# A change to a kernel

A Trainium2 kernel in raw Bass for eight cores. Each change is traced through the code before it is run; then its result is given, and at the end why.

## The inputs

From the reference program:

~~~python
kernel_name = 'mk_seq_preln_d1_jaxref_2048_bbc73f'
def setup_inputs(seed: int = 0):
    np.random.seed(seed)
    _w = jnp.asarray
    def _L0_attn_setup():
        import jax, jax.numpy as jnp
        import numpy as np
        B, T, D_IN, D_OUT = (2, 2048, 2048, 2048)
        N_HEADS, N_KV_HEADS = (32, 8)
        HEAD_DIM = D_OUT // N_HEADS
        N_REP = N_HEADS // N_KV_HEADS
        ROPE_BASE = 10000.0
        def _rope_freqs(head_dim, length, base=ROPE_BASE):
            theta = 1.0 / base ** (jnp.arange(0, head_dim, 2, dtype=jnp.float32) / head_dim)
            pos = jnp.arange(length, dtype=jnp.float32)
            freqs = jnp.outer(pos, theta)
            return (jnp.cos(freqs), jnp.sin(freqs))
        def _apply_rope(x, cos, sin):
            half = x.shape[-1] // 2
            x1, x2 = (x[..., :half], x[..., half:])
            c = cos[None, None, :, :]
            s = sin[None, None, :, :]
            return jnp.concatenate([x1 * c - x2 * s, x2 * c + x1 * s], axis=-1)
        key = jax.random.key(seed)
        ks = jax.random.split(key, 5)
        scale = 1.0 / np.sqrt(D_IN)
        return {'x': jax.random.normal(ks[0], (B, T, D_IN), dtype=jnp.float32), 'Wq': jax.random.normal(ks[1], (D_IN, D_OUT), dtype=jnp.float32) * scale, 'Wk': jax.random.normal(ks[2], (D_IN, N_KV_HEADS * HEAD_DIM), dtype=jnp.float32) * scale, 'Wv': jax.random.normal(ks[3], (D_IN, N_KV_HEADS * HEAD_DIM), dtype=jnp.float32) * scale, 'Wo': jax.random.normal(ks[4], (D_OUT, D_OUT), dtype=jnp.float32) * scale}
    _L0_attn_in = _L0_attn_setup()
    def _L0_ffn_setup():
        import jax, jax.numpy as jnp
        import numpy as np
        SEQ, BS, D, F, E = (1024, 2, 2048, 2048, 8)
        key = jax.random.key(seed)
        ks = jax.random.split(key, 8)
        s = 0.02
        return {'hidden_states': jax.random.normal(ks[0], (SEQ, BS, D), jnp.float32), 'router_w': jax.random.normal(ks[1], (D, E), jnp.float32) * s, 'gate_w': jax.random.normal(ks[2], (E, D, F), jnp.float32) * s, 'up_w': jax.random.normal(ks[3], (E, D, F), jnp.float32) * s, 'down_w': jax.random.normal(ks[4], (E, F, D), jnp.float32) * s, 'shared_gate_w': jax.random.normal(ks[5], (D, F), jnp.float32) * s, 'shared_up_w': jax.random.normal(ks[6], (D, F), jnp.float32) * s, 'shared_down_w': jax.random.normal(ks[7], (F, D), jnp.float32) * s}
    _L0_ffn_in = _L0_ffn_setup()
    _d = {
        "L0_attn_x": _L0_attn_in["x"],
        "L0_attn_Wq": _L0_attn_in["Wq"],
        "L0_attn_Wk": _L0_attn_in["Wk"],
        "L0_attn_Wv": _L0_attn_in["Wv"],
        "L0_attn_Wo": _L0_attn_in["Wo"],
        "L0_ffn_router_w": _L0_ffn_in["router_w"],
        "L0_ffn_gate_w": _L0_ffn_in["gate_w"],
        "L0_ffn_up_w": _L0_ffn_in["up_w"],
        "L0_ffn_down_w": _L0_ffn_in["down_w"],
        "L0_ffn_shared_gate_w": _L0_ffn_in["shared_gate_w"],
        "L0_ffn_shared_up_w": _L0_ffn_in["shared_up_w"],
        "L0_ffn_shared_down_w": _L0_ffn_in["shared_down_w"],
    }
    _x0 = _d["L0_attn_x"]
    _d["L0_attn_x"] = jax.random.normal(jax.random.fold_in(jax.random.key(seed), 1), (2, 4096, 2048), dtype=_x0.dtype)
    del _x0
    return _d
~~~

## The kernel

This version passes the check below. Parts that the changes do not touch are left out, as marked.

~~~python
import contextlib
import numpy as np
import ml_dtypes
import concourse.bass as bass
import concourse.mybir as mybir
from concourse.bass_utils import run_bass_kernel_spmd
F32 = mybir.dt.float32
BF16 = mybir.dt.bfloat16
AF = mybir.ActivationFunctionType
ALU = mybir.AluOpType
AX = mybir.AxisListType
BFNP = ml_dtypes.bfloat16
I32 = mybir.dt.int32
U8 = mybir.dt.uint8
D = 2048
T = 4096
NT = 1024
NDC = 16
NBLK = 8
BT = 512
NPAIR = 16
LAG = 3
NP = 6
KB = 1024
NE = 8
NSB = 15
NSL = NSB * 128
NC1 = 16
NC2 = 8
XLATE = 3
NU = 4
class Mem:
    def __init__(self, nc):
        def din(name, shape, dtype):
            return nc.dram_tensor(name, shape, dtype, kind="ExternalInput").ap()
        self.d_xbt = din("xbt", [D, T], F32)
        self.d_xot = din("xot", [D, NT], F32)
        self.d_wq = din("wq_l", [16, 128, 16, 128], F32)
        self.d_wk = din("wk_l", [128, 16, 512], F32)
        self.d_wv = din("wv_l", [128, 16, 512], F32)
        self.d_wo = din("wo_l", [4, 128, 16, 512], F32)
        self.d_rw = din("rw_l", [128, 128], F32)
        self.d_xtok = din("xtok", [NT, D], F32)
        self.d_wgu = din("wgu_l", [NE, NC1, 128, 4096], F32)
        self.d_wdn = din("wdn_l", [NE, NC2, 128, 4096], F32)
        self.d_sgu = din("sgu_l", [NC1, 128, 4096], F32)
        self.d_sdn = din("sdn_l", [NC2, 128, 4096], F32)
        self.d_id = din("identf", [128, 128], F32)
        self.d_idb = din("identb", [128, 128], BF16)
        self.d_ltri = din("ltri", [128, 128], BF16)
        self.d_tok = din("tokid", [128, 16], I32)
        self.d_rt = din("rotT", [128, 128], BF16)
        self.d_ck = din("crepk", [128, T], BF16)
        self.d_sk = din("srepk", [128, T], BF16)
        self.d_cq = din("crepq", [128, NT], BF16)
        self.d_sq = din("srepq", [128, NT], BF16)
        self.d_msk = din("cmask", [128, 64], BF16)
        self.d_cn = din("consts", [128, 40], F32)
        self.d_y = nc.dram_tensor("y", [NT, D], F32, kind="ExternalOutput").ap()
        def dram(name, shape, dtype):
            return nc.dram_tensor(name, shape, dtype, kind="Internal").ap()
        self.d_xln = dram("xln_dram", [NT, D], BF16)
        self.d_x1 = dram("x1_dram", [128, NC2 * 8 * 256], F32)
        self.d_res = dram("res_dram", [128, NC2 * 8 * 256], F32)
        self.d_slot = dram("slot_dram", [NSL, 2], I32)
        self.d_yc = [dram(f"yc_dram{c}", [NSL, 256], F32) for c in range(NC2)]
        base = (nc.sbuf_base + 31) // 32 * 32
        R0 = base
        R2 = R0 + 32 * KB
        R1 = R2 + 32 * KB
        R3 = R1 + 33 * KB
        R5 = R3 + 32 * KB
        RES = R5 + 13 * KB
        assert RES + 64 * KB <= nc.sbuf_base + nc.sbuf_bytes_remaining
        def at(name, shape, dtype, off):
            return nc.alloc_sbuf_tensor_at(name, shape, dtype, offset=off).ap()
        self.k_sb = at("k_sb", [128, 4 * T], BF16, R0)
        self.v_sb = at("v_sb", [128, 32 * 768], BF16, RES)
        self.xown = [at(f"xown{i}", [128, NDC * 512], BF16, R2 + 16 * KB * i) for i in range(2)]
        self.ctx_sb = at("ctx_sb", [128, NDC * NT], BF16, R3)
        cur = [R5]
        def r5(name, shape, dtype):
            off = (cur[0] + 31) // 32 * 32
            cur[0] = off + shape[1] * (2 if dtype == BF16 else 4)
            assert cur[0] <= R5 + 13 * KB
            return at(name, shape, dtype, off)
        self.consts = r5("consts_sb", [128, 40], F32)
        self.ident = r5("ident_sb", [128, 128], F32)
# ... lines 89 to 128 left out
        self.wo_sb = [at("wo_sb0", [128, NDC * 512], BF16, R2),
                      at("wo_sb1", [128, NDC * 512], BF16, R2 + 16 * KB),
                      at("wo_sb2", [128, NDC * 512], BF16, R0 + 16 * KB),
                      at("wo_sb3", [128, NDC * 512], BF16, RES + 48 * KB)]
        self.xt = [at(f"xt{i}", [128, D], F32, RES + 8 * KB * i) for i in range(3)]
        self.xln = [at(f"xln{i}", [128, D], BF16, W8 + 4 * KB * i) for i in range(2)]
        self.xlnT = at("xlnT", [128, NDC * NT], BF16, R1)
        SM = RES + 24 * KB
        self.bst = at("bst", [128, 24], F32, SM)
        self.mv = at("mv", [128, 2], F32, SM + 128)
        self.sd2 = at("sd2", [128, 1], F32, SM + 160)
        self.nmr = at("nmr", [128, 1], F32, SM + 192)
        self.w8 = at("w8", [128, 8], F32, SM + 224)
        self.mx8 = at("mx8", [128, 1], F32, SM + 256)
        self.cnt = at("cnt", [128, 64], F32, SM + 320)
        self.off = at("off", [128, 72], F32, SM + 640)
        self.nb = at("nb", [128, 8], F32, SM + 960)
        self.bs = at("bs", [128, 8], F32, SM + 1024)
        self.rk = at("rk", [128, 64], F32, SM + 1088)
        self.sl8 = at("sl8", [128, 8], F32, SM + 1408)
        self.ebf = at("ebf", [128, 16], F32, SM + 1472)
        self.places = at("places", [128, 64 * KB], U8, R0)
        self.ring = [self.places[:, 8 * KB * p:8 * KB * (p + 1)].bitcast(BF16) for p in range(8)]
        self.hsT = at("hsT", [128, NC1 * NT], BF16, R3)
        self.s1 = [at("s1_0", [128, 512], BF16, R1 + 32 * KB), r5("s1_1", [128, 512], BF16)]
        self.stg = [at(f"stg{i}", [128, 1024], F32, R1 + 4 * KB * i) for i in range(NU)]
        self.xsT = at("xsT", [128, NDC * NSL], BF16, RES)
        self.xrow = at("xrow", [128, D], BF16, RES + 60 * KB)
        self.hT = at("hT", [128, NC1 * NSL], BF16, R1)
        self.sl = [at(f"sl{i}", [128, 128], F32, W8 + 512 * i) for i in range(4)]
        self.h = [at(f"h{i}", [128, 128], BF16, W8 + 2 * KB + 256 * i) for i in range(4)]
        self.yst = [at(f"yst{i}", [128, 5 * 256], F32, RES + 5 * KB * i) for i in range(3)]
        self.yg = [at(f"yg{i}", [128, 8 * 256], F32, RES + 16 * KB + 8 * KB * i) for i in range(2)]
        self.rs = [at(f"rs{i}", [128, 8 * 256], F32, RES + 32 * KB + 8 * KB * i) for i in range(2)]
        with contextlib.ExitStack() as st:
            def ps(name, shape):
                return st.enter_context(nc.psum_tensor(name, shape, F32)).ap()
            self.ps_k = [ps(f"ps_k{i}", [128, 512]) for i in range(2)]
            self.ps_v = [ps(f"ps_v{i}", [128, 512]) for i in range(2)]
            self.ps_r = [ps(f"ps_r{i}", [128, 512]) for i in range(2)]
            self.ps_sum = ps("ps_sum", [128, 512])
            self.ps_ssq = ps("ps_ssq", [128, 512])
        with contextlib.ExitStack() as st:
            def ps(name, shape):
                return st.enter_context(nc.psum_tensor(name, shape, F32)).ap()
            self.ps_sc = [ps(f"ps_sc{i}", [128, 1024]) for i in range(2)]
            self.ps_ca = ps("ps_ca", [128, 512])
            self.ps_cb = ps("ps_cb", [128, 512])
            self.ps_q = [ps(f"ps_q{i}", [128, 512]) for i in range(2)]
        with contextlib.ExitStack() as st:
            def ps(name, shape, dtype=F32):
                return st.enter_context(nc.psum_tensor(name, shape, dtype)).ap()
            self.ps_w = [ps(f"ps_w{i}", [128, 512]) for i in range(4)]
            self.ps_t = [ps(f"ps_t{i}", [128, 1024], BF16) for i in range(2)]
            self.ps_l = [ps(f"ps_l{i}", [128, 512]) for i in range(2)]
class Sems:
    NAMES = (
        "cn id rt msk ck wk wv x0 x1 x2 init dch "
        "sm sq ssq xc var sd rc kp ka kr kt kd vp ve "
        "wq0 wq1 qp qa qr q34 sc ex mk av cev cs "
        "k2 zero zs wo0 wo1 wo2 wo3 xi0 xi1 xi2 wm xa st rt2 rs2 xl tt xt0 xt1 "
        "x1s0 x1s1 x1s2 xls0 xls1 lg lgr oh rkp scr slt slf eb rwl rwc sca slr xr "
        "si hh da ul0 ul1 ul2 ul3 us0 us1 us2 us3 "
        "rg0 rg1 rg2 rg3 rg4 rg5 rg6 rg7 bk es ev tt2 dmm hv ye ys0 ys1 ys2 "
        "ga0 ga1 rl0 rl1 fa yo0 yo1"
    ).split()
    def __init__(self, nc):
        self.at = {n: nc.alloc_semaphore("s_" + n) for n in self.NAMES}
    def __getitem__(self, name):
        return self.at[name]
def gp_program(e, m, S):
    for n in range(NBLK + 2):
        if n == 1:
            e.dma_start(out=m.wk_sb.rearrange("p (c m) -> p c m", c=NDC), in_=m.d_wk).then_inc(S["wk"], 16)
            e.dma_start(out=m.wv_sb.rearrange("p (c m) -> p c m", c=NDC), in_=m.d_wv).then_inc(S["wv"], 16)
        if n >= 3:
            e.wait_ge(S["vp"], 4 * (n - 2))
        src = m.d_xbt[:, n * BT:(n + 1) * BT] if n < NBLK else m.d_xot[:, (n - NBLK) * BT:(n - NBLK + 1) * BT]
        e.dma_start(out=m.xring[(n + 1) % 3].rearrange("p (c t) -> p c t", c=NDC),
                    in_=src.rearrange("(c p) t -> p c t", p=128)).then_inc(S[f"x{(n + 1) % 3}"], 16)
    e.dma_start(out=m.rw_sb, in_=m.d_rw).then_inc(S["rwl"], 16)
    e.wait_ge(S["vp"], 4 * NBLK)
    for pair in range(NPAIR):
        if pair >= 2:
            e.wait_ge(S["qp"], 2 * (pair - 1))
        e.dma_start(out=m.wqslab[pair % 2].rearrange("p (c m) -> p c m", c=NDC),
                    in_=m.d_wq[pair]).then_inc(S[f"wq{pair % 2}"], 16)
        if pair == 11:
            e.wait_ge(S["sc"], 48 * 8)
            load_wo(e, m, S, 2)
    e.wait_ge(S["qp"], 2 * NPAIR - 1)
    load_wo(e, m, S, 0)
    e.wait_ge(S["qp"], 2 * NPAIR)
    load_wo(e, m, S, 1)
    e.wait_ge(S["cs"], 2 * NPAIR)
    load_wo(e, m, S, 3)
    def shared(k):
        src = m.d_sgu[k] if k < NC1 else m.d_sdn[k - NC1]
        e.dma_start(out=m.ring[k % 8], in_=src).then_inc(S[f"rg{k % 8}"], 16)
    e.wait_ge(S["sc"], 48 * NPAIR)
    shared(0)
    shared(1)
    e.wait_ge(S["wm"], 32)
    for k in range(2, 8):
        shared(k)
    e.wait_ge(S["slt"], 1)
    e.wait_ge(S["scr"], 1)
    e.wait_ge(S["zs"], 16)
    for i in range(8):
        e.indirect_dma_start(m.d_slot, bass.IndirectOffsetOnAxis(ap=m.idx[:, i:i + 1], axis=0),
                             m.pair_sb[:, 2 * i:2 * i + 2], None).then_inc(S["sca"], 16)
    e.wait_ge(S["slr"], 16)
    e.wait_ge(S["xls0"], 64)
    e.wait_ge(S["xls1"], 64)
    for j in range(3):
        e.wait_ge(S[f"x1s{j}"], (48, 48, 32)[j])
    def rows(b):
        if b >= 1:
            e.wait_ge(S["tt"], 16 + 2 * b)
        e.indirect_dma_start(m.xrow, None, m.d_xln,
                             bass.IndirectOffsetOnAxis(ap=m.slot_sb[:, 2 * b:2 * b + 1], axis=0)
                             ).then_inc(S["xr"], 16)
    rows(0)
    for k in range(NC1):
        e.wait_ge(S["rwc"], 2 * (k + 1))
        shared(8 + k)
        if 1 <= k - XLATE + 1 < NSB:
            rows(k - XLATE + 1)
    for b in range(NC1 - XLATE + 1, NSB):
        rows(b)
    for cc in range(NC1 + NC2):
        for ex in range(NE):
            if cc == 0:
                e.wait_ge(S["dmm"], 8 * (ex + 1))
            else:
                e.wait_ge(S["bk"], NSB * (cc - 1) + ex + 8)
            src = m.d_wgu[ex, cc] if cc < NC1 else m.d_wdn[ex, cc - NC1]
            e.dma_start(out=m.ring[ex], in_=src).then_inc(S[f"rg{ex}"], 16)
        if cc > NC1:
            gather_rows(e, m, S, cc - NC1 - 1)
    gather_rows(e, m, S, NC2 - 1)
def load_wo(e, m, S, dc):
    e.dma_start(out=m.wo_sb[dc].rearrange("p (c n) -> p c n", c=NDC), in_=m.d_wo[dc]).then_inc(S[f"wo{dc}"], 16)
def gather_rows(e, m, S, c):
    for j in range(3):
        e.wait_ge(S[f"ys{j}"], 16 * (c + 1))
    if c >= 2:
        e.wait_ge(S[f"yo{c % 2}"], 16 * (c // 2))
    else:
        e.wait_ge(S["bk"], NSB * NC1)
    for i in range(8):
        e.indirect_dma_start(m.yg[c % 2][:, i * 256:(i + 1) * 256], None, m.d_yc[c],
                             bass.IndirectOffsetOnAxis(ap=m.idx[:, i:i + 1], axis=0)
                             ).then_inc(S[f"ga{c % 2}"], 16)
def sp_program(e, m, S):
    e.dma_start(out=m.consts, in_=m.d_cn).then_inc(S["cn"], 16)
    e.dma_start(out=m.ident, in_=m.d_id).then_inc(S["id"], 16)
    e.dma_start(out=m.rt_sb, in_=m.d_rt).then_inc(S["rt"], 16)
# ... lines 287 to 290 left out
    for n in range(NBLK + 2):
        if n >= 1:
            e.wait_ge(S["rc"], n)
        if n < NBLK:
            cs, sn = m.d_ck[:, n * BT:(n + 1) * BT], m.d_sk[:, n * BT:(n + 1) * BT]
        else:
            cs, sn = m.d_cq[:, (n - NBLK) * BT:(n - NBLK + 1) * BT], m.d_sq[:, (n - NBLK) * BT:(n - NBLK + 1) * BT]
        e.dma_start(out=m.ck_sb, in_=cs).then_inc(S["ck"], 16)
        e.dma_start(out=m.sk_sb, in_=sn).then_inc(S["ck"], 16)
    e.wait_ge(S["zero"], 1)
    e.dma_start(out=m.d_slot.rearrange("(b p) k -> p b k", p=128),
                in_=m.slot_sb.rearrange("p (b k) -> p b k", k=2)).then_inc(S["zs"], 16)
    e.wait_ge(S["av"], 48 * NPAIR)
    x1v = m.d_x1.rearrange("p (q i f) -> p q i f", q=NC2, i=8)
    def tile_in(i):
        e.dma_start(out=m.xt[i % 3], in_=m.d_xtok[i * 128:(i + 1) * 128, :]).then_inc(S[f"xi{i % 3}"], 16)
    for i in range(3):
        tile_in(i)
    for i in range(8):
        e.wait_ge(S["xa"], 4 * (i + 1))
        e.dma_start(out=x1v[:, :, i, :], in_=m.xt[i % 3].rearrange("p (q f) -> p q f", q=NC2)
                    ).then_inc(S[f"x1s{i % 3}"], 16)
        e.wait_ge(S["xl"], i + 1)
# ... lines 314 to 323 left out
    def half_in(u):
        e.dma_start(out=m.stg[u % NU], in_=m.d_x1[:, u * 1024:(u + 1) * 1024]).then_inc(S[f"ul{u % NU}"], 16)
# ... lines 326 to 333 left out
    for j in range(NU):
        e.wait_ge(S[f"us{j}"], 64)
    e.wait_ge(S["bk"], NSB * NC1)
    yv = m.d_y.rearrange("(i p) d -> p i d", p=128)
    def result(c):
        e.wait_ge(S["fa"], c + 1)
        e.dma_start(out=yv[:, :, c * 256:(c + 1) * 256], in_=m.yg[c % 2].rearrange("p (i f) -> p i f", i=8)
                    ).then_inc(S[f"yo{c % 2}"], 16)
    for c in range(NC2):
        if c >= 2:
            e.wait_ge(S["fa"], c - 1)
        e.dma_start(out=m.rs[c % 2], in_=m.d_res[:, c * 2048:(c + 1) * 2048]).then_inc(S[f"rl{c % 2}"], 16)
        for j in range(3):
            e.wait_ge(S["ye"], NSB * c + 5 * (j + 1))
            e.dma_start(out=m.d_yc[c].rearrange("(b p) f -> p b f", p=128)[:, 5 * j:5 * j + 5, :],
                        in_=m.yst[j].rearrange("p (b f) -> p b f", b=5)).then_inc(S[f"ys{j}"], 16)
        if c >= 1:
            result(c - 1)
    result(NC2 - 1)
    e.wait_ge(S["yo0"], 64)
    e.wait_ge(S["yo1"], 64)
def pe_program(e, m, S):
    def mm(out, lhsT, rhs, start, stop):
        return e.matmul(out, lhsT, rhs, start=start, stop=stop, skip_group_check=True)
    def sums(n):
        xb = m.xring[(n + 1) % 3]
        e.wait_ge(S[f"x{(n + 1) % 3}"], 16 * (n // 3 + 1))
        if n >= 1:
            e.wait_ge(S["xc"], n)
        for c in range(NDC):
            i = mm(m.ps_sum, m.ones_w, xb[:, c * BT:(c + 1) * BT], c == 0, c == NDC - 1)
        i.then_inc(S["sm"], 1)
    def squares(n):
        e.wait_ge(S["sq"], n + 1)
        if n >= 1:
            e.wait_ge(S["var"], n)
        for c in range(NDC):
            i = mm(m.ps_ssq, m.ones_w, m.xsq[:, c * BT:(c + 1) * BT], c == 0, c == NDC - 1)
        i.then_inc(S["ssq"], 1)
    def rotate(k):
        e.wait_ge(S["ka"], k + 1)
        if k >= 2:
            e.wait_ge(S["kt"], k - 1)
        mm(m.ps_r[k % 2], m.rt_sb, m.ka_t[k % 2], True, True).then_inc(S["kr"], 1)
    e.wait_ge(S["init"], 1)
    e.wait_ge(S["rt"], 16)
# ... lines 380 to 411 left out
    def q_part(pair, th, c):
        if c == 0:
            if th == 0:
                e.wait_ge(S[f"wq{pair % 2}"], 16 * (pair // 2 + 1))
            if pair >= 1:
                e.wait_ge(S["q34"], 2 * (pair - 1) + th + 1)
        i = mm(m.ps_q[th], m.wqslab[pair % 2][:, c * 128:(c + 1) * 128],
               m.xown[th][:, c * 512:(c + 1) * 512], c == 0, c == NDC - 1)
        if c == NDC - 1:
            i.then_inc(S["qp"], 1)
    def q_rotate(pair, th):
        e.wait_ge(S["qa"], 2 * pair + th + 1)
        mm(m.ps_q[th], m.rt_sb, m.qa, True, True).then_inc(S["qr"], 1)
    e.wait_ge(S["kd"], 4 * NBLK)
    e.wait_ge(S["ve"], 4 * NBLK)
# ... lines 427 to 432 left out
    for pair in range(NPAIR):
        kch = (3 - pair // 4) * T
        qs = m.qslot[pair % 2]
        for qb in range(2):
# ... lines 437 to 440 left out
            for g in range(nk + LAG):
                if g < nk:
                    lo = max(0, 32 * g - 512 * qb)
                    sc = m.ps_sc[n_sc % 2]
                    if n_sc >= 2:
                        e.wait_ge(S["ex"], n_sc - 1)
                    mm(sc[:, lo:512], m.k_sb[0:64, kch + g * 128: kch + (g + 1) * 128],
                       qs[0:64, qb * 512 + lo:(qb + 1) * 512], True, True)
                    mm(sc[:, 512 + lo:1024], m.k_sb[64:128, kch + g * 128: kch + (g + 1) * 128],
                       qs[64:128, qb * 512 + lo:(qb + 1) * 512], True, True).then_inc(S["sc"], 1)
                    n_sc += 1
                a = g - LAG
                if a >= 0:
                    lo = max(0, 32 * a - 512 * qb)
                    P = m.pslot[(first + a) % NP]
# ... lines 456 to 458 left out
                    else:
                        e.wait_ge(S["ex"], first + a + 1)
                    if a == 0 and blk >= 1:
                        e.wait_ge(S["cev"], blk)
                    v0 = a * 768 + (pair // 4) * 192
                    mm(m.ps_ca[:, lo:512], m.v_sb[:, v0:v0 + 128], P[:, lo:512], a == 0, a == nk - 1)
                    mm(m.ps_cb[:, lo:512], m.v_sb[:, v0 + 64:v0 + 192], P[:, 512 + lo:1024],
                       a == 0, a == nk - 1).then_inc(S["av"], 1)
                if pair + 1 < NPAIR:
                    if g < 16:
                        q_part(pair + 1, qb, g)
                    if qb == 1 and g == 4:
                        q_rotate(pair + 1, 0)
                    if qb == 1 and g == 20:
                        q_rotate(pair + 1, 1)
    def turn(k, src, group):
        if k >= 2:
            e.wait_ge(S[f"xt{k % 2}"], k // 2)
        for j in range(8):
            c = 8 * group + j
            t = e.transpose(m.ps_t[k % 2][:, j * 128:(j + 1) * 128], src[:, c * 128:(c + 1) * 128], m.identb)
        t.then_inc(S["tt"], 1)
    def turn_tile(i):
        e.wait_ge(S["xl"], i + 1)
        turn(2 * i, m.xln[i % 2], 0)
        turn(2 * i + 1, m.xln[i % 2], 1)
    def route_tile(i):
        for j in range(2):
            e.wait_ge(S[f"xt{j}"], i + 1)
        if i >= 2:
            e.wait_ge(S["lgr"], i - 1)
        for c in range(NDC):
            t = mm(m.ps_l[i % 2][:, 0:8], m.xlnT[:, c * NT + i * 128: c * NT + (i + 1) * 128],
                   m.rw_sb[:, c * 8:(c + 1) * 8], c == 0, c == NDC - 1)
        t.then_inc(S["lg"], 1)
    e.wait_ge(S["cs"], 2 * NPAIR)
    e.wait_ge(S["k2"], 48)
    for i in range(8):
        for dc in range(4):
            if i == 0:
                e.wait_ge(S[f"wo{dc}"], 16)
            else:
                e.wait_ge(S["xa"], 4 * (i - 1) + dc + 1)
            for c in range(NPAIR):
                t = mm(m.ps_w[dc], m.ctx_sb[:, c * NT + i * 128: c * NT + (i + 1) * 128],
                       m.wo_sb[dc][:, c * 512:(c + 1) * 512], c == 0, c == NPAIR - 1)
            t.then_inc(S["wm"], 1)
        if i >= 1:
            turn_tile(i - 1)
# ... lines 508 to 514 left out
    e.wait_ge(S["oh"], 8)
    mm(m.ps_l[0][:, 0:64], m.ltri, m.ohot, True, True)
    mm(m.ps_l[1][:, 0:64], m.ones_w, m.ohot, True, True).then_inc(S["rkp"], 1)
    def turn_rows(b):
        e.wait_ge(S["xr"], 16 * (b + 1))
        turn(16 + 2 * b, m.xrow, 0)
        turn(17 + 2 * b, m.xrow, 1)
    for k in range(NC1):
        e.wait_ge(S[f"rg{k % 8}"], 16 * (k // 8 + 1))
        w = m.ring[k % 8]
        for th in range(2):
            n = 2 * k + th
            if n >= 2:
                e.wait_ge(S["si"], n - 1)
            else:
                e.wait_ge(S["xa"], 32)
            for c in range(NDC):
                t = mm(m.ps_w[th], w[:, c * 256:c * 256 + 128],
                       m.xlnT[:, c * NT + th * 512: c * NT + (th + 1) * 512], c == 0, c == NDC - 1)
            if n >= 2:
                e.wait_ge(S["hh"], n - 1)
            for c in range(NDC):
                t = mm(m.ps_w[2 + th], w[:, c * 256 + 128:c * 256 + 256],
                       m.xlnT[:, c * NT + th * 512: c * NT + (th + 1) * 512], c == 0, c == NDC - 1)
            t.then_inc(S["rwc"], 1)
        if k >= XLATE:
            turn_rows(k - XLATE)
    e.wait_ge(S["hh"], 2 * NC1)
    for q in range(NC2):
        k = NC1 + q
        e.wait_ge(S[f"rg{k % 8}"], 16 * (k // 8 + 1))
        w = m.ring[k % 8]
        for i in range(8):
            n = 8 * q + i
            if n >= 4:
                e.wait_ge(S["da"], n - 3)
            for f in range(NC1):
                t = mm(m.ps_w[n % 4][:, 0:256], m.hsT[:, f * NT + i * 128: f * NT + (i + 1) * 128],
                       w[:, f * 256:(f + 1) * 256], f == 0, f == NC1 - 1)
            t.then_inc(S["dmm"], 1)
        if NC1 + q - XLATE < NSB:
            turn_rows(NC1 + q - XLATE)
    e.wait_ge(S["eb"], 1)
    place = []
    for b in range(NSB):
        r = e.alloc_register(f"place{b}")
        e.reg_load(r, m.eblk[0:1, b:b + 1])
        place.append(r)
    def block(n, b, rows):
        with e.register(f"at{n}") as r:
            e.reg_mov(r, place[b])
            v = e.snap(r, donate=True, min_val=0, max_val=7 * 16)
            start = e.lower_val(v * 512)
            for c in range(16):
                step = v * 512 + c * 512
                w = m.places[:, bass.ds(step, 512)].bitcast(BF16)
                t = mm(m.ps_w[n % 4][:, 0:256], rows[:, c * NSL + b * 128: c * NSL + (b + 1) * 128], w,
                       c == 0, c == 15)
                e.free_register(bass.RegisterHandle(name=t.ins.ins[0].regref, engine=mybir.EngineType.PE))
                if c > 0:
                    e.free_register(e.lower_val(step))
            e.free_register(start)
        t.then_inc(S["bk"], 1)
    def turn_h(n):
        c, b = n // NSB, n % NSB
        g = 4 * c + b // 4
        if b % 4 == 0:
            if g >= 2:
                e.wait_ge(S["hv"], g - 1)
        e.wait_ge(S["ev"], n + 1)
        t = e.transpose(m.ps_t[g % 2][:, (b % 4) * 128:(b % 4 + 1) * 128], m.h[n % 4], m.identb)
        t.then_inc(S["tt2"], 1)
    e.wait_ge(S["xt0"], 8 + NSB)
    e.wait_ge(S["xt1"], 8 + NSB)
    e.wait_ge(S["da"], 64)
    for cc in range(NC1 + NC2):
        if cc == NC1:
            turn_h(NSB * NC1 - 2)
            turn_h(NSB * NC1 - 1)
            e.wait_ge(S["hv"], 4 * NC1)
        for b in range(NSB):
            n = NSB * cc + b
            if b < NE:
                e.wait_ge(S[f"rg{b}"], 16 * (4 + cc))
            if cc < NC1:
                if n >= 4:
                    e.wait_ge(S["ev"], n - 3)
                block(n, b, m.xsT)
                if n >= 2:
                    turn_h(n - 2)
            else:
                k = n - NSB * NC1
                if k >= 4:
                    e.wait_ge(S["ye"], k - 3)
                block(n, b, m.hT)
def act_program(e, m, S):
    eps = m.consts[0:1, 2:3]
    def squares(n):
        e.wait_ge(S[f"x{(n + 1) % 3}"], 16 * (n // 3 + 1))
        if n >= 1:
            e.wait_ge(S["ssq"], n)
        e.activation(m.xsq, m.xring[(n + 1) % 3], AF.Square).then_inc(S["sq"], 1)
    def root(n):
        e.wait_ge(S["var"], n + 1)
        e.activation(m.rstd, m.rstd, AF.Sqrt, bias=m.consts[:, 2:3]).then_inc(S["sd"], 1)
# ... lines 620 to 639 left out
    def q_copy(pair, th):
        e.wait_ge(S["qp"], 2 * pair + th + 1)
        if 2 * pair + th >= 1:
            e.wait_ge(S["q34"], 2 * pair + th)
        e.copy(m.qa, m.ps_q[th]).then_inc(S["qa"], 1)
    for th in range(2):
        q_copy(0, th)
    n_ex = 0
    for pair in range(NPAIR):
        for qb in range(2):
            for g in range(16 * (qb + 1)):
                lo = max(0, 32 * g - 512 * qb)
                e.wait_ge(S["sc"], n_ex + 1)
                if n_ex >= NP:
                    e.wait_ge(S["av"], n_ex - NP + 1)
                e.activation(m.pslot[n_ex % NP].rearrange("p (h q) -> p h q", h=2)[:, :, lo:512],
                             m.ps_sc[n_ex % 2].rearrange("p (h q) -> p h q", h=2)[:, :, lo:512], AF.Exp,
                             bias=m.consts[:, 0:1]).then_inc(S["ex"], 1)
                n_ex += 1
                if qb == 1 and pair + 1 < NPAIR:
                    if g == 2:
                        q_copy(pair + 1, 0)
# ... lines 662 to 664 left out
    def norm_tile(i):
        e.wait_ge(S["st"], i + 1)
        e.activation(m.sd2, m.mv[:, 1:2], AF.Sqrt, bias=m.consts[:, 2:3]).then_inc(S["rt2"], 1)
        e.wait_ge(S["rs2"], i + 1)
        if i >= 2:
            e.wait_ge(S["tt"], 2 * (i - 1))
            e.wait_ge(S[f"xls{i % 2}"], 16 * (i // 2))
        e.activation(m.xln[i % 2], m.xt[i % 3], AF.Identity, bias=m.nmr, scale=m.sd2).then_inc(S["xl"], 1)
    def copy_tile(i):
        e.wait_ge(S["tt"], 2 * i + 2)
        e.copy(xT3[:, 8:16, i * 128:(i + 1) * 128], m.ps_t[1].rearrange("p (c t) -> p c t", c=8)).then_inc(S["xt1"], 1)
# ... lines 676 to 685 left out
    def copy_rows(b):
        e.wait_ge(S["tt"], 16 + 2 * b + 2)
        e.copy(xs3[:, 8:16, b * 128:(b + 1) * 128], m.ps_t[1].rearrange("p (c t) -> p c t", c=8)
               ).then_inc(S["xt1"], 1)
    for k in range(NC1):
        for th in range(2):
            n = 2 * k + th
            e.wait_ge(S["rwc"], n + 1)
            if n >= 2:
                e.wait_ge(S["hh"], n - 1)
            e.activation(m.s1[th], m.ps_w[th], AF.Silu).then_inc(S["si"], 1)
        if k >= XLATE:
            copy_rows(k - XLATE)
# ... lines 699 to 701 left out
    def copy_h(g):
        c, b0 = g // 4, 4 * (g % 4)
        w = 128 * min(4, NSB - b0)
        e.wait_ge(S["tt2"], NSB * c + b0 + w // 128)
        if g == 0:
            for j in range(NU):
                e.wait_ge(S[f"us{j}"], 64)
        e.copy(m.hT[:, c * NSL + b0 * 128: c * NSL + b0 * 128 + w], m.ps_t[g % 2][:, 0:w]).then_inc(S["hv"], 1)
    def copy_h_after(n):
        b = n % NSB
        if b % 4 == 3 or b == NSB - 1:
            copy_h(4 * (n // NSB) + b // 4)
    e.wait_ge(S["xls0"], 64)
    e.wait_ge(S["xls1"], 64)
    for n in range(NSB * NC1):
        b = n % NSB
        e.wait_ge(S["bk"], n + 1)
        if n >= 4:
            e.wait_ge(S["ev"], n - 3)
        e.activation(m.sl[n % 4], m.ps_w[n % 4][:, 0:128], AF.Silu,
                     scale=score[:, 2 * b + 1:2 * b + 2]).then_inc(S["es"], 1)
        if n >= 2:
            copy_h_after(n - 2)
    copy_h_after(NSB * NC1 - 2)
    copy_h_after(NSB * NC1 - 1)
    for n in range(NSB * NC2):
        c, b = n // NSB, n % NSB
        e.wait_ge(S["bk"], NSB * NC1 + n + 1)
        if c >= 1 and b % 5 == 0:
            e.wait_ge(S[f"ys{b // 5}"], 16 * c)
        e.copy(m.yst[b // 5][:, (b % 5) * 256:(b % 5 + 1) * 256],
               m.ps_w[(NSB * NC1 + n) % 4][:, 0:256]).then_inc(S["ye"], 1)
def dve_program(e, m, S):
    n_ch = 0
    def settle(i):
        nonlocal n_ch
        n_ch += 1
        i.then_inc(S["dch"], 1)
        e.wait_ge(S["dch"], n_ch)
# ... lines 741 to 745 left out
    def centre(n):
        xb = m.xring[(n + 1) % 3].rearrange("p (c t) -> p c t", c=NDC)
        e.wait_ge(S["sm"], n + 1)
        settle(e.tensor_scalar(m.mean, m.ps_sum, m.consts[:, 1:2], None, ALU.mult))
        e.wait_ge(S["sq"], n + 1)
        mean_bc = m.mean.rearrange("p (c t) -> p c t", c=1).to_broadcast([128, NDC, 512])
        e.tensor_tensor(xb, xb, mean_bc, ALU.subtract).then_inc(S["xc"], 1)
# ... lines 753 to 780 left out
    for n in range(NBLK):
        centre(n + 1)
        for kc in range(4):
# ... lines 784 to 788 left out
            e.wait_ge(S["kr"], k + 1)
            e.tensor_tensor(m.kt4, m.ps_r[k % 2], m.srk, ALU.mult).then_inc(S["kt"], 1)
            e.wait_ge(S["kt"], k + 1)
            e.tensor_tensor(m.k_sb[:, (3 - kc) * T + n * BT: (3 - kc) * T + (n + 1) * BT], m.kt3, m.kt4,
                            ALU.add).then_inc(S["kd"], 1)
        e.wait_ge(S["kd"], 4 * (n + 1))
        spread(n + 1)
    centre(NBLK + 1)
    spread(NBLK + 1)
    def q_rope(pair, th):
        sl = slice(th * 512, (th + 1) * 512)
        e.wait_ge(S["qr"], 2 * pair + th + 1)
        if 2 * pair + th >= 1:
            e.wait_ge(S["q34"], 2 * pair + th)
        e.tensor_tensor(m.t3h, m.qa, m.crq[:, sl], ALU.mult)
        settle(e.tensor_tensor(m.t4h, m.ps_q[th], m.srq[:, sl], ALU.mult))
        if pair >= 2:
            e.wait_ge(S["sc"], 48 * (pair - 1) - 32 * (1 - th))
        e.tensor_tensor(m.qslot[pair % 2][:, sl], m.t3h, m.t4h, ALU.add).then_inc(S["q34"], 1)
    def evict(blk):
        qb = blk % 2
        e.wait_ge(S["av"], 48 * (blk // 2) + (16, 48)[qb])
        e.tensor_copy(m.ca[qb], m.ps_ca)
        e.tensor_copy(m.cb[qb], m.ps_cb).then_inc(S["cev"], 1)
    def divide(blk):
        pair, qb = blk // 2, blk % 2
        e.wait_ge(S["cev"], blk + 1)
        if blk >= 1:
            e.wait_ge(S["cs"], blk)
        e.reciprocal(m.rc[0:64, :], m.ca[qb][64:128, :])
        settle(e.reciprocal(m.rc[64:128, :], m.cb[qb][0:64, :]))
        dst = m.ctx_sb[:, pair * NT + qb * 512: pair * NT + (qb + 1) * 512]
        e.tensor_tensor(dst[0:64, :], m.ca[qb][0:64, :], m.rc[0:64, :], ALU.mult)
        e.tensor_tensor(dst[64:128, :], m.cb[qb][64:128, :], m.rc[64:128, :], ALU.mult).then_inc(S["cs"], 1)
    e.wait_ge(S["msk"], 16)
    for th in range(2):
        q_rope(0, th)
    mk2 = m.msk_sb.rearrange("p (h q) -> p h q", h=2)
    for pair in range(NPAIR):
        for qb in range(2):
            blk = 2 * pair + qb
            if qb == 1:
# ... lines 831 to 833 left out
                divide(blk - 1)
                if pair + 1 < NPAIR:
                    q_rope(pair + 1, 0)
            elif blk >= 1:
                evict(blk - 1)
            for v in range(16):
                n = 48 * pair + (0, 32)[qb] + v
                P = m.pslot[n % NP].rearrange("p (h q) -> p h q", h=2)[:, :, 32 * v:32 * v + 32]
                e.wait_ge(S["ex"], n + 1)
                e.tensor_tensor(P, P, mk2, ALU.mult).then_inc(S["mk"], 1)
                if qb == 1 and v == 6 and pair + 1 < NPAIR:
                    q_rope(pair + 1, 1)
    evict(2 * NPAIR - 1)
    divide(2 * NPAIR - 1)
    xT3 = m.xlnT.rearrange("p (c t) -> p c t", c=NDC)
    wts = m.consts[:, 8:16]
    def copy_tile(i):
        e.wait_ge(S["tt"], 2 * i + 1)
        e.tensor_copy(xT3[:, 0:8, i * 128:(i + 1) * 128], m.ps_t[0].rearrange("p (c t) -> p c t", c=8)
                      ).then_inc(S["xt0"], 1)
    def route_tile(i):
        lg = m.ps_l[i % 2][:, 0:8]
        e.wait_ge(S["lg"], i + 1)
        settle(e.reduce_max(m.gm[:, i:i + 1], lg, axis=AX.X))
        i1 = e.scalar_tensor_tensor(m.w8, lg, m.gm[:, i:i + 1], wts, ALU.is_equal, ALU.mult)
        i1.then_inc(S["lgr"], 1)
        e.wait_ge(S["lgr"], i + 1)
        settle(e.reduce_max(m.mx8, m.w8, axis=AX.X))
        e.tensor_scalar(m.ohot[:, i * 8:(i + 1) * 8], wts, m.mx8, None, ALU.is_equal).then_inc(S["oh"], 1)
        e.wait_ge(S["oh"], i + 1)
    for i in range(8):
        xt = m.xt[i % 3]
        e.wait_ge(S[f"xi{i % 3}"], 16 * (i // 3 + 1))
        for dc in range(4):
            sl = slice(dc * 512, (dc + 1) * 512)
            e.wait_ge(S["wm"], 4 * i + dc + 1)
            e.tensor_tensor(xt[:, sl], m.ps_w[dc], xt[:, sl], ALU.add).then_inc(S["xa"], 1)
            e.wait_ge(S["xa"], 4 * i + dc + 1)
            t = e.bn_stats(m.bst[:, dc * 6:(dc + 1) * 6], xt[:, sl])
        settle(t)
        e.bn_aggr(m.mv, m.bst).then_inc(S["st"], 1)
        e.wait_ge(S["rt2"], i + 1)
        settle(e.reciprocal(m.sd2, m.sd2))
        e.scalar_tensor_tensor(m.nmr, m.mv[:, 0:1], m.consts[:, 5:6], m.sd2, ALU.mult, ALU.mult).then_inc(S["rs2"], 1)
        if i >= 1:
            copy_tile(i - 1)
# ... lines 880 to 888 left out
    e.memset(m.nb, 1.0)
    e.memset(m.bs, 0.0)
    e.memset(m.ebf, 0.0)
    settle(e.tensor_copy(m.cnt, m.ps_l[1][:, 0:64]))
    for i in range(8):
        settle(e.tensor_tensor(m.off[:, 8 * i + 8:8 * i + 16], m.off[:, 8 * i:8 * i + 8],
                               m.cnt[:, 8 * i:8 * i + 8], ALU.add))
    for k in range(1, 8):
        settle(e.scalar_tensor_tensor(m.nb, m.off[:, 64:72], m.consts[:, 16 + k:17 + k], m.nb,
                                      ALU.is_gt, ALU.add))
    for ex in range(7):
        settle(e.tensor_tensor(m.bs[:, ex + 1:ex + 2], m.bs[:, ex:ex + 1], m.nb[:, ex:ex + 1], ALU.add))
    settle(e.tensor_tensor(m.rk, m.rk, m.off[:, 0:64], ALU.add))
    rk3 = m.rk.rearrange("p (i x) -> p i x", i=8)
    settle(e.tensor_scalar(m.nb, m.bs, m.consts[:, 17:18], None, ALU.mult))
    settle(e.tensor_tensor(rk3, rk3, m.nb.rearrange("p (i x) -> p i x", i=1).to_broadcast([128, 8, 8]), ALU.add))
    settle(e.tensor_tensor(m.rk, m.rk, m.ohot, ALU.mult))
    settle(e.reduce_sum(m.sl8, rk3, axis=AX.X))
    e.tensor_copy(m.idx, m.sl8).then_inc(S["slt"], 1)
    for ex in range(NE):
        settle(e.scalar_tensor_tensor(m.ebf, m.consts[:, 24:40], m.bs[:, ex:ex + 1], m.ebf, ALU.is_ge, ALU.add))
    settle(e.tensor_scalar(m.ebf, m.ebf, 16.0, -16.0, ALU.mult, ALU.add))
    e.tensor_copy(m.eblk, m.ebf).then_inc(S["eb"], 1)
    xs3 = m.xsT.rearrange("p (c t) -> p c t", c=NDC)
    def copy_rows(b):
        e.wait_ge(S["tt"], 16 + 2 * b + 1)
        e.tensor_copy(xs3[:, 0:8, b * 128:(b + 1) * 128], m.ps_t[0].rearrange("p (c t) -> p c t", c=8)
                      ).then_inc(S["xt0"], 1)
    for k in range(NC1):
        for th in range(2):
            n = 2 * k + th
            e.wait_ge(S["si"], n + 1)
            e.tensor_tensor(m.hsT[:, k * NT + th * 512: k * NT + (th + 1) * 512], m.s1[th], m.ps_w[2 + th],
                            ALU.mult).then_inc(S["hh"], 1)
        if k >= XLATE:
            copy_rows(k - XLATE)
    for n in range(64):
        u = n // 4
        r = m.stg[u % NU][:, (n % 4) * 256:(n % 4 + 1) * 256]
        if n % 4 == 0:
            e.wait_ge(S[f"ul{u % NU}"], 16 * (u // NU + 1))
        e.wait_ge(S["dmm"], n + 1)
        e.tensor_tensor(r, m.ps_w[n % 4][:, 0:256], r, ALU.add).then_inc(S["da"], 1)
        if n % 8 == 7 and NC1 + n // 8 - XLATE < NSB:
            copy_rows(NC1 + n // 8 - XLATE)
# ... lines 934 to 936 left out
    for n in range(NSB * NC1):
        b = n % NSB
        e.wait_ge(S["es"], n + 1)
        if n >= 4:
            e.wait_ge(S["tt2"], n - 3)
        e.scalar_tensor_tensor(m.h[n % 4], m.ps_w[n % 4][:, 128:256], score[:, 2 * b + 1:2 * b + 2],
                               m.sl[n % 4], ALU.mult, ALU.mult).then_inc(S["ev"], 1)
    for c in range(NC2):
        e.wait_ge(S[f"ga{c % 2}"], 128 * (c // 2 + 1))
        e.wait_ge(S[f"rl{c % 2}"], 16 * (c // 2 + 1))
        e.tensor_tensor(m.yg[c % 2], m.yg[c % 2], m.rs[c % 2], ALU.add).then_inc(S["fa"], 1)
def build_program():
    nc = bass.Bass("TRN2", target_bir_lowering=False)
    m = Mem(nc)
    S = Sems(nc)
    with nc.Block() as blk:
        @blk.sync
        def _(e):
            sp_program(e, m, S)
        @blk.gpsimd
        def _(e):
            gp_program(e, m, S)
        @blk.tensor
        def _(e):
            pe_program(e, m, S)
        @blk.scalar
        def _(e):
            act_program(e, m, S)
        @blk.vector
        def _(e):
            dve_program(e, m, S)
    return nc
_PROG = None
def _get_prog():
    global _PROG
    if _PROG is None:
        _PROG = build_program()
    return _PROG
def _rope_tables():
    theta = (1.0 / (np.float32(10000.0) **
                    (np.arange(0, 64, 2, dtype=np.float32) / np.float32(64.0))))
    pos = np.arange(T, dtype=np.float32)
    fr = np.outer(pos, theta).astype(np.float32)
    return np.cos(fr), np.sin(fr)
def _slab4(w):
    return np.ascontiguousarray(
        w.reshape(16, 128, 16, 128).transpose(2, 1, 0, 3))
def kernel(L0_attn_x, L0_attn_Wq, L0_attn_Wk, L0_attn_Wv, L0_attn_Wo,
           L0_ffn_router_w, L0_ffn_gate_w, L0_ffn_up_w, L0_ffn_down_w,
           L0_ffn_shared_gate_w, L0_ffn_shared_up_w, L0_ffn_shared_down_w):
    x = np.asarray(L0_attn_x, dtype=np.float32)
    nc = _get_prog()
    cosf, sinf = _rope_tables()
    crepk = np.tile(cosf.T, (4, 1)).astype(BFNP)
    srepk = np.tile(sinf.T, (4, 1)).astype(BFNP)
    ident = np.eye(128, dtype=np.float32)
    R = np.zeros((128, 128), dtype=np.float32)
    for blk0 in (0, 64):
# ... lines 995 to 1003 left out
    consts = np.tile(row, (128, 1))
# ... lines 1005 to 1019 left out
    def gate_up(g, u):
        both = np.stack([np.asarray(g, np.float32).reshape(-1, 16, 128, NC1, 128),
                         np.asarray(u, np.float32).reshape(-1, 16, 128, NC1, 128)], axis=4)
        return np.ascontiguousarray(both.transpose(0, 3, 2, 1, 4, 5)).reshape(-1, NC1, 128, 4096)
    def down(w):
        return np.ascontiguousarray(np.asarray(w, np.float32).reshape(-1, 16, 128, NC2, 256)
                                    .transpose(0, 3, 2, 1, 4)).reshape(-1, NC2, 128, 4096)
# ... lines 1027 to 1031 left out
    for c in range(8):
# ... lines 1033 to 1036 left out
        crepq = np.tile(cosf[own].T, (4, 1)).astype(np.float32) / 8.0
        srepq = np.tile(sinf[own].T, (4, 1)).astype(np.float32) / 8.0
        sarr = np.arange(128)[:, None]
        qarr = np.arange(32)[None, :]
        cmask = np.tile((sarr <= 4 * qarr + jj).astype(np.float32), (1, 2))
# ... lines 1042 to 1057 left out
~~~

## The check

Each version is built for the chip and then run in the instruction-level simulator with its race detector on. The run must end, and the outputs must be finite and agree with the reference within bounds. A version can fail by a data race, a semaphore race, a deadlock, NaN or inf, wrong values, a read of memory that it has not written, or a refusal by the build. The simulator fills memory that was never written with NaN and refuses most reads of bytes that still belong to an earlier tile. The race detector takes semaphore waits and drains, with what follows from them, as order. Queue order serves between TensorE's matmuls and transposes, except in the row-tile case below; on another engine it does not order a compute instruction's write after an earlier compute instruction's read, whatever the distance. It also counts as data races, when nothing orders them, two engines on one PSUM bank and 32-partition quadrant, reads included; two matmuls from different row tiles of one tiling mode into one bank and quadrant; and two Pool instructions in which different Q7 cores both read or both write the same 16 partitions, the cores being counted from each operand's start partition. A wait on an engine's compute instruction covers its earlier compute instructions. Most reads of SBUF or PSUM bytes last written under another tensor's name are refused, padding included.

## Change 1, to the kernel above

~~~diff
--- before.py
+++ after.py
@@ -11,7 +11,6 @@
 AX = mybir.AxisListType
 BFNP = ml_dtypes.bfloat16
 I32 = mybir.dt.int32
-U8 = mybir.dt.uint8
 D = 2048
 T = 4096
 NT = 1024
@@ -29,6 +28,14 @@
 NC2 = 8
 XLATE = 3
 NU = 4
+CAST_PAIR = 5
+N_CAST = 6 + CAST_PAIR * (NPAIR - 1) + 3 + 6 + NC1
+N_CAST1 = N_CAST - NE * NC2
+CASTS = [(cc, ex) for cc in range(NC1) for ex in sorted((0, 4, 2, 6, 1, 5, 3, 7)[
+    :N_CAST1 * (cc + 1) // NC1 - N_CAST1 * cc // NC1])]
+CASTS += [(cc, ex) for cc in range(NC1, NC1 + NC2) for ex in range(NE)]
+assert len(CASTS) == N_CAST
+CAST_AT = {c: k for k, c in enumerate(CASTS)}
 class Mem:
     def __init__(self, nc):
         def din(name, shape, dtype):
@@ -62,6 +69,7 @@
         self.d_xln = dram("xln_dram", [NT, D], BF16)
         self.d_x1 = dram("x1_dram", [128, NC2 * 8 * 256], F32)
         self.d_res = dram("res_dram", [128, NC2 * 8 * 256], F32)
+        self.d_cast = [dram(f"cast_dram{k}", [128, 4096], BF16) for k in range(N_CAST)]
         self.d_slot = dram("slot_dram", [NSL, 2], I32)
         self.d_yc = [dram(f"yc_dram{c}", [NSL, 256], F32) for c in range(NC2)]
         base = (nc.sbuf_base + 31) // 32 * 32
@@ -147,8 +155,9 @@
         self.rk = at("rk", [128, 64], F32, SM + 1088)
         self.sl8 = at("sl8", [128, 8], F32, SM + 1408)
         self.ebf = at("ebf", [128, 16], F32, SM + 1472)
-        self.places = at("places", [128, 64 * KB], U8, R0)
-        self.ring = [self.places[:, 8 * KB * p:8 * KB * (p + 1)].bitcast(BF16) for p in range(8)]
+        self.places = at("places", [128, 8 * 4096], BF16, R0)
+        self.places_at = R0
+        self.ring = [self.places[:, 4096 * p:4096 * (p + 1)] for p in range(8)]
         self.hsT = at("hsT", [128, NC1 * NT], BF16, R3)
         self.s1 = [at("s1_0", [128, 512], BF16, R1 + 32 * KB), r5("s1_1", [128, 512], BF16)]
         self.stg = [at(f"stg{i}", [128, 1024], F32, R1 + 4 * KB * i) for i in range(NU)]
@@ -189,7 +198,7 @@
         "k2 zero zs wo0 wo1 wo2 wo3 xi0 xi1 xi2 wm xa st rt2 rs2 xl tt xt0 xt1 "
         "x1s0 x1s1 x1s2 xls0 xls1 lg lgr oh rkp scr slt slf eb rwl rwc sca slr xr "
         "si hh da ul0 ul1 ul2 ul3 us0 us1 us2 us3 "
-        "rg0 rg1 rg2 rg3 rg4 rg5 rg6 rg7 bk es ev tt2 dmm hv ye ys0 ys1 ys2 "
+        "rg0 rg1 rg2 rg3 rg4 rg5 rg6 rg7 cast0 cast1 bk es ev tt2 dmm hv ye ys0 ys1 ys2 "
         "ga0 ga1 rl0 rl1 fa yo0 yo1"
     ).split()
     def __init__(self, nc):
@@ -197,6 +206,15 @@
     def __getitem__(self, name):
         return self.at[name]
 def gp_program(e, m, S):
+    n_cast = 0
+    def cast():
+        nonlocal n_cast
+        cc, ex = CASTS[n_cast]
+        if n_cast >= 2:
+            e.wait_ge(S[f"cast{n_cast % 2}"], 16 * (n_cast // 2))
+        src = m.d_wgu[ex, cc] if cc < NC1 else m.d_wdn[ex, cc - NC1]
+        e.dma_start(out=m.d_cast[n_cast], in_=src).then_inc(S[f"cast{n_cast % 2}"], 16)
+        n_cast += 1
     for n in range(NBLK + 2):
         if n == 1:
             e.dma_start(out=m.wk_sb.rearrange("p (c m) -> p c m", c=NDC), in_=m.d_wk).then_inc(S["wk"], 16)
@@ -206,6 +224,8 @@
         src = m.d_xbt[:, n * BT:(n + 1) * BT] if n < NBLK else m.d_xot[:, (n - NBLK) * BT:(n - NBLK + 1) * BT]
         e.dma_start(out=m.xring[(n + 1) % 3].rearrange("p (c t) -> p c t", c=NDC),
                     in_=src.rearrange("(c p) t -> p c t", p=128)).then_inc(S[f"x{(n + 1) % 3}"], 16)
+        if 3 <= n < 9:
+            cast()
     e.dma_start(out=m.rw_sb, in_=m.d_rw).then_inc(S["rwl"], 16)
     e.wait_ge(S["vp"], 4 * NBLK)
     for pair in range(NPAIR):
@@ -216,10 +236,17 @@
         if pair == 11:
             e.wait_ge(S["sc"], 48 * 8)
             load_wo(e, m, S, 2)
+        if pair >= 1:
+            for j in range(CAST_PAIR):
+                e.wait_ge(S["sc"], 48 * (pair - 1) + 8 * j + 1)
+                cast()
     e.wait_ge(S["qp"], 2 * NPAIR - 1)
     load_wo(e, m, S, 0)
     e.wait_ge(S["qp"], 2 * NPAIR)
     load_wo(e, m, S, 1)
+    for j in range(3):
+        e.wait_ge(S["sc"], 48 * (NPAIR - 1) + 8 * j + 1)
+        cast()
     e.wait_ge(S["cs"], 2 * NPAIR)
     load_wo(e, m, S, 3)
     def shared(k):
@@ -228,6 +255,9 @@
     e.wait_ge(S["sc"], 48 * NPAIR)
     shared(0)
     shared(1)
+    for i in range(6):
+        e.wait_ge(S["wm"], 4 * (i + 1))
+        cast()
     e.wait_ge(S["wm"], 32)
     for k in range(2, 8):
         shared(k)
@@ -252,17 +282,23 @@
     for k in range(NC1):
         e.wait_ge(S["rwc"], 2 * (k + 1))
         shared(8 + k)
+        cast()
         if 1 <= k - XLATE + 1 < NSB:
             rows(k - XLATE + 1)
     for b in range(NC1 - XLATE + 1, NSB):
         rows(b)
+    e.wait_ge(S["cast0"], 16 * ((N_CAST + 1) // 2))
+    e.wait_ge(S["cast1"], 16 * (N_CAST // 2))
     for cc in range(NC1 + NC2):
         for ex in range(NE):
             if cc == 0:
                 e.wait_ge(S["dmm"], 8 * (ex + 1))
             else:
                 e.wait_ge(S["bk"], NSB * (cc - 1) + ex + 8)
-            src = m.d_wgu[ex, cc] if cc < NC1 else m.d_wdn[ex, cc - NC1]
+            if (cc, ex) in CAST_AT:
+                src = m.d_cast[CAST_AT[cc, ex]]
+            else:
+                src = m.d_wgu[ex, cc] if cc < NC1 else m.d_wdn[ex, cc - NC1]
             e.dma_start(out=m.ring[ex], in_=src).then_inc(S[f"rg{ex}"], 16)
         if cc > NC1:
             gather_rows(e, m, S, cc - NC1 - 1)
@@ -560,20 +596,23 @@
         r = e.alloc_register(f"place{b}")
         e.reg_load(r, m.eblk[0:1, b:b + 1])
         place.append(r)
+    at = e.alloc_register("step_at")
+    whole = e.lower_ap(m.places[:, 0:256])
     def block(n, b, rows):
-        with e.register(f"at{n}") as r:
-            e.reg_mov(r, place[b])
-            v = e.snap(r, donate=True, min_val=0, max_val=7 * 16)
-            start = e.lower_val(v * 512)
-            for c in range(16):
-                step = v * 512 + c * 512
-                w = m.places[:, bass.ds(step, 512)].bitcast(BF16)
-                t = mm(m.ps_w[n % 4][:, 0:256], rows[:, c * NSL + b * 128: c * NSL + (b + 1) * 128], w,
-                       c == 0, c == 15)
-                e.free_register(bass.RegisterHandle(name=t.ins.ins[0].regref, engine=mybir.EngineType.PE))
-                if c > 0:
-                    e.free_register(e.lower_val(step))
-            e.free_register(start)
+        e.reg_mov(at, place[b])
+        for c in range(16):
+            w = mybir.RegisterAccessPattern(ap=[[8 * 4096, 128], [1, 256]], dtype=BF16,
+                                            memsetref=whole.memsetref, regref=at.name,
+                                            is_regloc_offset=False, reg_ap_offset=at.name,
+                                            const_ap_offset=0, const_sub_tensor_id=0)
+            x = e.lower_ap(rows[:, c * NSL + b * 128: c * NSL + (b + 1) * 128])
+            out = e.lower_ap(m.ps_w[n % 4][:, 0:256])
+            t = e.add_instruction(mybir.InstMatmult(
+                name=e.bass.get_next_instruction_name(), ins=[w, x], outs=[out],
+                start_tensor_calc=c == 0, stop_tensor_calc=c == 15,
+                tile_size=(128, 128), tile_position=(0, 0), bass_skip_group_check=True))
+            if c < 15:
+                e.reg_add(at, at, 512)
         t.then_inc(S["bk"], 1)
     def turn_h(n):
         c, b = n // NSB, n % NSB
@@ -907,7 +946,7 @@
     e.tensor_copy(m.idx, m.sl8).then_inc(S["slt"], 1)
     for ex in range(NE):
         settle(e.scalar_tensor_tensor(m.ebf, m.consts[:, 24:40], m.bs[:, ex:ex + 1], m.ebf, ALU.is_ge, ALU.add))
-    settle(e.tensor_scalar(m.ebf, m.ebf, 16.0, -16.0, ALU.mult, ALU.add))
+    settle(e.tensor_scalar(m.ebf, m.ebf, 8.0 * KB, float(m.places_at - 8 * KB), ALU.mult, ALU.add))
     e.tensor_copy(m.eblk, m.ebf).then_inc(S["eb"], 1)
     xs3 = m.xsT.rearrange("p (c t) -> p c t", c=NDC)
     def copy_rows(b):
~~~

### Trace

1. The diff in order.
 - `U8` is removed. The constants `CAST_PAIR`, `N_CAST`, `N_CAST1`, `CASTS` and `CAST_AT` are added.
 - `d_cast` adds `N_CAST` internal DRAM tensors, [128, 4096] BF16.
 - `places` goes from U8 [128, 65536] to BF16 [128, 32768] at R0. `places_at` is added and `ring` is sliced by 4096.
 - Semaphores `cast0` and `cast1` are added.
 - `gp_program`: `cast()` is defined and called in five places. Two final waits follow, and the ring loads may take `d_cast` as source.
 - `pe_program`: `block` builds its matmuls by hand, with one register `at` holding the address.
 - `dve_program`: the `ebf` scaling changes to 8192 and `R0 - 8192`.

2. Counts. `N_CAST` = 6 + 5*15 + 3 + 6 + 16 = 106, and `N_CAST1` = 106 - 64 = 42. The slice lengths are 42*(cc+1)//16 - 42*cc//16: for cc=0, 2-0 = 2; for cc=1, 5-2 = 3; for cc=15, 42-39 = 3. They telescope to 42, and 64 down-projection entries follow, so the assert holds. The calls are: n=3..8 gives 6; pairs 1..15 times 5 gives 75; then 3, 6 and 16. The total is 106, so `CASTS[n_cast]` stays in range and every tensor is written.

3. Is `d_cast` always written before it is read? `CAST_AT` maps an entry to its index k, and `cast()` writes `m.d_cast[n_cast]` from the same (cc, ex). The readers come after `e.wait_ge(S["cast0"], 16 * ((N_CAST + 1) // 2))` = 848 and `cast1` at 16*53 = 848. Even indices 0..104 are 53 casts, and so are the odd ones. The full counts mean that all the data has landed; the Trainium skill (DMA: Bandwidth & Descriptors) says that the same queue would not order such a read, and here the waits do.

4. Can two casts in flight blur one semaphore? Cast 2 waits for `cast0` >= 16, which is cast 0 alone. Cast 3 waits for `cast1` >= 16. Cast 50 waits for `cast0` >= 400, casts 0..48 on that parity, 25 of them. Cast 105 waits for `cast1` >= 832, 52 casts. At most one is outstanding per semaphore, so no partial increments of another DMA can satisfy a wait.

5. Legality of the cast DMA. The source is F32 DRAM, the destination BF16 DRAM, and it is issued from GpSimd; the same skill page ties cast to that path. The shapes agree: `d_wgu[ex, cc]` and `d_wdn[ex, cc - NC1]` are both [128, 4096]. The later load into `ring[ex]` is BF16 to BF16, [128, 4096] on each side. The rounding F32 to BF16 occurs once, as before, so the values are unchanged.

6. Could the new Pool waits form a cycle? At pair 1, `wq1` is issued first, then the casts wait for `sc` >= 1, 9, 17, 25, 33. Pair 0 on the PE gives 48 `sc` increments and needs `wq0` and `wq1`, both issued already. At pair 11, `sc` >= 384 is below what pair 10's casts already waited for (48*9+33 = 465); then the casts wait for 481..513, within pair 10 of the PE, which needs `wq` for pair 11, issued at the head of this iteration. At pair 15 the last wait is 48*14+33 = 705, within PE pair 14. The load for pair p+1 is held until `sc` 48(p-1)+33 is reached, in PE pair p-1, and it is needed only in PE pair p. No cycle forms.

7. The remaining casts. The three after `load_wo(1)` wait for `sc` 721, 729 and 737; PE pair 15 needs no further Pool load. The six wait for `wm` 4..24. These need `wo0`..`wo3`, all issued above, and `xa` from VectorE, fed by the SP tiles; `shared(2)` and later are not needed by the output projection. In the `NC1` loop the cast follows `shared(8 + k)` and precedes `rows`, and its only wait is on an earlier cast. Casts in flight finish without any engine, so these close.

8. The ring bytes. `4096 * p` BF16 elements is 8192p bytes, the old place. Total 32768*2 = 65536 bytes, no growth. Writers use `ring[...]` slices of `places`, so writer and reader keep one name. `rg` counts are the same: three shared loads per slot for k=0..23, then `16 * (4 + cc)`. Reuse of a slot still waits for `bk` >= 15(cc-1)+ex+8, unchanged.

9. Does the register hold the right address? `ebf` counts the experts whose start is at most b, so it is 1..8. The new value is 8192*ebf + R0 - 8192 = R0 + 8192*expert, a byte address. All these are integers far below 2^24, exact in fp32 and in the int32 copy to `eblk`. The old value was 16*expert, times 512 bytes, giving 8192*expert as an offset in U8 elements. At c=15 the address is R0 + 8192*expert + 7680 and the read covers 512 bytes; for expert 7 it ends at R0 + 65536, exactly the end. So the unit and base fit a register holding an absolute address, which `is_regloc_offset=False` names. SBUF partition 0 begins at address 0 in the Trainium skill (SBUF), so R0 is the within-partition byte address.

10. Is `reg_ap_offset=at.name` added a second time? The old code freed both `t.ins.ins[0].regref` and the lowered step, which shows a separate base-adjusted address register beside the offset. The new descriptor names one register in both fields. How the builder uses the second field is not printed. Were it added to the first, the access would leave the tensor; `is_regloc_offset=False` and the folded-in R0 speak against it. This remains the main uncertainty.

11. The pattern `[[8 * 4096, 128], [1, 256]]` steps one row of `places` in dim 0 (32768 BF16 elements) and 256 contiguous ones, which satisfies the rule that partitions come from dim 0. `ins=[w, x]`: the old line reads `ins[0].regref` for the dynamic operand `w`, which was the moving one, so the order agrees. Stationary `x` is [128, 128] and output [128, 256] F32 in one bank. Start and stop flags are c==0 and c==15, the same as before.

12. Does `reg_add(at, at, 512)` overtake a matmul? Both are in PE program order, and the register add is a sequencer instruction after the matmul was handed on with its address. The final c=15 skips the add, and the next block's `reg_mov` reloads `at`. c=0 reads at +0, c=1 at +512, c=8 at +4096, as before. Registers: 15 places plus `at`, fewer than before. `place` loads still follow `S["eb"]`, raised by the copy after a `settle`.

13. Leftovers. `then_inc` on the last matmul of the block is kept, and `turn_h` and the PSUM bank waits on `ev` and `ye` are untouched. Whether left-out lines use `U8` or `eblk` cannot be seen; the printed uses are all converted. Two extra semaphores stay below the 256 on the core, of which some are reserved.

14. Weighing. DRAM ordering, semaphore parity, deadlock and byte ranges all close. The riskiest access is the hand-built moving operand of `block`; the line `float(m.places_at - 8 * KB)` with the 512-byte step makes its address right. What is left is builder acceptance or a doubled offset, neither shown by the printed lines. The forecast is a pass.

Verdict before the run: it passes the check (chance of passing: 77 in 100).

### Result

The version passed the check.

## Why change 1 passed

A near version failed with a semaphore race:

~~~text
SemaphoreRace: Pool (I-400) waits for semaphore $194 s_cast >= 16, which can be met by Pool (I-394) (incremented it to 16) and also by Pool (I-397) (incremented it to 32): on hardware the wait may pass after either.
~~~

From that version to this one:

~~~diff
--- before.py
+++ after.py
@@ -199,5 +199,5 @@
         "x1s0 x1s1 x1s2 xls0 xls1 lg lgr oh rkp scr slt slf eb rwl rwc sca slr xr "
         "si hh da ul0 ul1 ul2 ul3 us0 us1 us2 us3 "
-        "rg0 rg1 rg2 rg3 rg4 rg5 rg6 rg7 cast bk es ev tt2 dmm hv ye ys0 ys1 ys2 "
+        "rg0 rg1 rg2 rg3 rg4 rg5 rg6 rg7 cast0 cast1 bk es ev tt2 dmm hv ye ys0 ys1 ys2 "
         "ga0 ga1 rl0 rl1 fa yo0 yo1"
     ).split()
@@ -212,7 +212,7 @@
         cc, ex = CASTS[n_cast]
         if n_cast >= 2:
-            e.wait_ge(S["cast"], 16 * (n_cast - 1))
+            e.wait_ge(S[f"cast{n_cast % 2}"], 16 * (n_cast // 2))
         src = m.d_wgu[ex, cc] if cc < NC1 else m.d_wdn[ex, cc - NC1]
-        e.dma_start(out=m.d_cast[n_cast], in_=src).then_inc(S["cast"], 16)
+        e.dma_start(out=m.d_cast[n_cast], in_=src).then_inc(S[f"cast{n_cast % 2}"], 16)
         n_cast += 1
     for n in range(NBLK + 2):
@@ -288,5 +288,6 @@
     for b in range(NC1 - XLATE + 1, NSB):
         rows(b)
-    e.wait_ge(S["cast"], 16 * N_CAST)
+    e.wait_ge(S["cast0"], 16 * ((N_CAST + 1) // 2))
+    e.wait_ge(S["cast1"], 16 * (N_CAST // 2))
     for cc in range(NC1 + NC2):
         for ex in range(NE):
~~~

The easiest place to break was the counting of casts in flight. `cast()` lets a second DMA start before the first is known to be done, so each wait must be one that a single set of increments can meet. The near version kept one semaphore `cast` and waited for `16 * (n_cast - 1)`. Its message shows the first such wait, for 16, which I-394 could meet and I-397 could meet as well: two DMAs in flight on one semaphore.

Here the lines `e.wait_ge(S[f"cast{n_cast % 2}"], 16 * (n_cast // 2))` and the matching `then_inc` split the casts by parity. Cast 2 waits for `cast0` >= 16, which only cast 0 can supply; cast 3 waits for `cast1` >= 16, which only cast 1 can supply. Each semaphore therefore has at most one DMA outstanding.

The Trainium skill (DMA: Bandwidth & Descriptors) gives the rule: one semaphore per in-flight slot, because a later DMA's early engine increments can fill an earlier one's count.

The two closing waits, 16 * 53 = 848 on each semaphore, cover all 106 casts before any ring load reads `d_cast`. The hand-built matmul address is R0 + 8192 times the expert plus 512 per step, ending at R0 + 65536.

The trace in hindsight. The forecast was right. Step 4 decided it: one outstanding cast per semaphore, the point on which the near version failed. Step 3's final counts, 53 casts per parity and 848, recount correctly.

Step 6 holds at "`wq1` is issued first, then the casts wait": `if pair >= 2` puts no `qp` wait on pair 1, and the cast waits come after that load in the same iteration; its numbers 465, 481..513 and 705 recount.

The pass settles step 10's doubt for the simulator: the builder accepts the hand-built access pattern and the register is not added twice. That step rested on a guess about the builder. Whether the chip agrees is not run.

To carry over. When a change keeps two DMAs in flight on one queue, check that every increment a wait does not count is ordered after that wait or after the increments it counts, and that the final waits cover every DMA before its data is read.
